# A change to a kernel

A Trainium2 kernel in raw Bass. Each change is traced through the code before it is run; then its result is given, and at the end why.

## The inputs

From the reference program:

~~~python
kernel_name = 'mk_sandwich_d1_jaxref_r4_c83c6a'
~~~

The reference program's inputs, by name, type and shape:

~~~text
L0_attn_x: float32 [1, 4096, 512]
L0_attn_A_log: float32 [512, 16]
L0_attn_D_skip: float32 [512]
L0_attn_W_x: float32 [512, 96]
L0_attn_W_dt: float32 [64, 512]
L0_attn_b_dt: float32 [512]
L0_ffn_gate_w: float32 [512, 8]
L0_ffn_w1: float32 [8, 512, 2048]
L0_ffn_b1: float32 [8, 2048]
L0_ffn_w2: float32 [8, 2048, 512]
L0_ffn_b2: float32 [8, 512]
L0_ffn_wd: float32 [8, 512, 32]
L0_ffn_wu: float32 [8, 32, 512]
L0_ffn_sw1: float32 [512, 2048]
L0_ffn_sb1: float32 [2048]
L0_ffn_sw2: float32 [2048, 512]
L0_ffn_sb2: float32 [512]
L0_ffn_swd: float32 [512, 32]
L0_ffn_swu: float32 [32, 512]
~~~

## The kernel

This version passes the check below. Parts that the changes do not touch are left out, as marked.

~~~python
from contextlib import ExitStack
import concourse.bass as bass
from concourse import mybir
F32 = mybir.dt.float32
F32R = mybir.dt.float32r
I32 = mybir.dt.int32
ALU = mybir.AluOpType
ACT = mybir.ActivationFunctionType
AXX = mybir.AxisListType.X
P = 128
T, D = 4096, 512
NS, RANK = 16, 64
DT = D // P
CH = 512
CT = CH // P
NCH = T // CH
NT = T // P
E, K = 8, 2
CAP = int(T * 1.25 / E)
SLOTS = K * CAP
FF, LR = 4 * D, 32
# ... lines 22 to 27 stand in the diff
    eng.wait_ge(sem, value)
def pass_gate(eng, sem, value, gate):
    after(eng, sem, value)
    eng.sem_inc(gate, 1)
def prepare(nc, sem, const, early, x, A_log, D_skip, W_x, W_dt, b_dt, dt_d, dtx_d, bc_d, xT_d):
    ident, A_neg, eps, Dg = const["ident"], const["A_neg"], const["eps"], const["Dg"]
# ... lines 34 to 36 left out
        def sb(name, shape, dt=F32):
            return ctx.enter_context(nc.sbuf_tensor(name, shape, dt))
        def ring(name, n, shape):
            return [sb(f"{name}{q}", shape) for q in range(n)]
# ... lines 41 to 46 left out
        st, mv = ring("st", 2, [P, CT, 6]), ring("mv", 2, [P, CT, 2])
        sd, rstd, nmr = sb("sd", [P, CT]), ring("rstd", 2, [P, CT]), ring("nmr", 2, [P, CT])
        xpT = ring("xpT", 2, [NX + 1, CH])
        u, w1, low, lg = (sb(n, [P, DT, CH]) for n in ("a_u", "a_w1", "a_low", "a_lg"))
        dt, dx = ring("a_dt", 2, [P, DT, CH]), ring("a_dx", 2, [P, DT, CH])
        psT = [ctx.enter_context(nc.psum_tensor(f"a_psT{q}", [P, CH], F32)) for q in range(2)]
# ... lines 53 to 59 left out
        s_st, s_mv, s_sd, s_neg, s_rs, s_nm = (
            sem(f"a_{n}") for n in ("stats", "meanvar", "var_eps", "minus_mean", "rstd", "nmr"))
        s_xn, s_xT, s_xnT, s_xp, s_xpT, s_z = (
            sem(f"a_{n}") for n in ("normed", "transposed", "xnT", "xp", "xpT", "z"))
# ... lines 64 to 67 left out
        block = ctx.enter_context(nc.Block("prepare"))
# ... lines 69 to 153 left out
            def norm(c):
                act.wait_ge(s_nm, c + 1)
                a, q = xn[c % XR], c % 2
                for t in range(CT):
                    nc.scalar.activation(a[:, t, :], a[:, t, :], ACT.Identity, bias=nmr[q][:, t:t + 1],
                                         scale=rstd[q][:, t:t + 1]).then_inc(s_xn, 1)
# ... lines 160 to 188 left out
            def stats(c):
                q = c % 2
                dve.wait_ge(s_xin[c % XR], (c // XR + 1) * 16)
                for t in range(CT):
                    v.bn_stats(st[q][:, t, :], xn[c % XR][:, t, :]).then_inc(s_st, 1)
                after(dve, s_nm, c - 1)
                dve.wait_ge(s_st, (c + 1) * CT)
                for t in range(CT):
                    v.bn_aggr(mv[q][:, t, :], st[q][:, t, :]).then_inc(s_mv, 1)
# ... lines 198 to 273 left out
    cols = slice(c * CH, (c + 1) * CH)
# ... lines 275 to 279 left out
NU = NS * DT
U_RING, PR_RING = 6, 5
U_LEAD = 5
J = FC + 1
BT = 4
FB = T // (BT * P) - 1
L3 = 3 * LR
# ... lines 287 to 301 left out
def mix(nc, sem, const, early, x, dt_d, dtx_d, bc_d, xT_d, w, ws_d, lgT_d, x1_d, xt_d, sh_d):
    ident, A_neg, mv1, Dg = const["ident"], const["A_neg"], const["mv_x1"], const["Dg"]
# ... lines 304 to 306 left out
    with ExitStack() as ctx:
        def sb(name, shape, dt=F32):
            return ctx.enter_context(nc.sbuf_tensor(name, shape, dt))
# ... lines 310 to 318 left out
        st, mv, st2 = sb("b_st", [P, CT, 6]), sb("b_mv", [P, CT, 2]), sb("b_st2", [P, CT, 6])
        sd, rstd, nmr = sb("b_sd", [P, CT]), sb("b_rstd", [P, CT]), sb("b_nmr", [P, CT])
# ... lines 321 to 323 left out
        Xh, Xl = sb("Xh", [P, DT, CH], F32R), sb("Xl", [P, DT, CH], F32R)
        hh, hl = sb("hhs", [P, HH_RING, CH], F32R), sb("hls", [P, HH_RING, CH], F32R)
        L1h, L1l = sb("sL1h", [P, DT, P], F32R), sb("sL1l", [P, DT, P], F32R)
        L2 = sb("sL2", [L3, D], F32R)
        g0, hh0 = sb("g0", [P, CH]), sb("b_low_h", [L3, CH], F32R)
        b1T, b2bc = sb("sb1T", [P, FC]), sb("sb2bc", [P, D])
        yst = two("ysh", [P, D]) + xn
        psA = [ctx.enter_context(nc.psum_tensor(f"b_psA{q}", [P, CH], F32)) for q in range(2)]
        psY = ctx.enter_context(nc.psum_tensor("b_psY", [P, CT, P], F32))
        psH = ctx.enter_context(nc.psum_tensor("b_psH", [P, CH], F32))
        psS = [ctx.enter_context(nc.psum_tensor(f"b_psS{t}", [P, D], F32)) for t in range(BT)]
        s_c0, s_half = sem("b_carry_zero"), sem("b_minus_half")
        s_dA, s_u, s_h, s_cd, s_pd, s_y, s_yc = (
            sem(f"b_{n}") for n in ("dA", "u", "h", "carry", "hC", "y_added", "pass_added"))
        s_ys, s_st, s_mv, s_sd, s_rs, s_nm, s_yn, s_st2, s_mv1, s_sd2, s_rs2, s_nm2 = (
            sem(f"b_{n}") for n in ("y_out", "stats", "meanvar", "var_eps", "rstd", "nmr", "normed", "stats2",
                                    "meanvar_x1", "var_eps2", "rstd2", "nmr2"))
        s_x1 = [sem(f"b_x1_{q}") for q in range(2)]
        s_neg, s_neg2 = sem("b_minus_mean"), sem("b_minus_mean2")
        s_out = sem("b_x1_stored")
# ... lines 344 to 347 left out
        s_mm1, s_ev, s_g, s_h0a, s_h0, s_hh, s_hl, s_mm2, s_yev = (
            sem(f"b_{n}") for n in ("hidden", "hidden_out", "gelu", "low_rank_hi", "low_rank_h", "h_hi", "h_lo", "mm2",
# ... lines 350 to 356 stand in the diff
        s_stat, s_pad, s_lhi, s_llo, s_l2 = (sem(f"b_{n}") for n in ("static_in", "pad", "low_hi", "low_lo", "low_up"))
        block = ctx.enter_context(nc.Block("mix"))
# ... lines 359 to 412 left out
            def rows(a, c, t):
                return a[c * CH + t * P:c * CH + (t + 1) * P, :]
# ... lines 415 to 473 left out
        def _(act):
# ... lines 475 to 492 left out
            def norm(c, t):
                act.wait_ge(s_nm, c + 1)
                nc.scalar.activation(ys[c % 2][:, t, :], ys[c % 2][:, t, :], ACT.Identity, bias=nmr[:, t:t + 1],
                                     scale=rstd[:, t:t + 1]).then_inc(s_yn, 1)
# ... lines 497 to 557 left out
            for g in range(END):
                s, n, c, k = g // NS, g % NS, g // NU, g % NU
                if g + 2 < UNITS:
# ... lines 561 to 566 stand in the diff
                    take(s - 1)
# ... lines 568 to 588 left out
        def _(dve):
# ... lines 590 to 599 left out
            def weigh(g):
                dve.wait_ge(s_h, g + 1)
                after(dve, s_y, g - PR_RING + 1)
                C_in(dve, g)
                nc.vector.tensor_tensor(pr[g % PR_RING][:, :], psA[g % 2][:, :], C_of(g), ALU.mult)\
                    .then_inc(s_pd, 1)
            def stats(c, t):
                dve.wait_ge(s_ys, (c + 1) * DT)
                nc.vector.bn_stats(st[:, t, :], ys[c % 2][:, t, :]).then_inc(s_st, 1)
# ... lines 609 to 625 left out
            def low_rank_lo(b):
                dve.wait_ge(s_h0a, b + 1)
                third = slice(2 * LR, L3)
                nc.vector.tensor_tensor(hh0[third, :], g0[third, :], hh0[third, :].bitcast(F32), ALU.subtract)\
# ... lines 630 to 641 stand in the diff
                nc.vector.tensor_tensor(L1l[:, :, 0:L3].rearrange("p a (g n) -> p a g n", g=3),
# ... lines 643 to 702 left out
            def residual(c, o):
                pool.wait_ge(s_yn, c * CT + o + 2)
                nc.gpsimd.dma_start(ys[c % 2][:, o:o + 2, :],
                                    x[c * CH + o * P:c * CH + (o + 2) * P, :].rearrange("(t p) d -> p t d", p=P),
                                    accum_op=ALU.add).then_inc(s_x1[o // 2], 16)
# ... lines 708 to 773 left out
            def add(g):
                s, n = g // NS, g % NS
                if n == 0:
                    after(pe, s_ys, s)
                pe.wait_ge(s_pd, g + 1)
                for t in range(CT):
                    last = nc.tensor.matmul(psY[:, t, :], pr[g % PR_RING][:, t * P:(t + 1) * P], ident[:, :],
                                            start=(n == 0 and t == 0), stop=False, is_transpose=True,
                                            skip_group_check=True)
                last.then_inc(s_y, 1)
# ... lines 784 to 845 left out
SB = T // (BT * P)
ST = SLOTS // P
EB = ((0, 2), (2, 4), (6, 4))
# ... lines 849 to 851 left out
FRONT = (2, 6, 10, 14)
# ... lines 853 to 899 stand in the diff
        psT = [ctx.enter_context(nc.psum_tensor(f"c_psT{q}", [P, DT, P], F32)) for q in range(2)]
        psY = [ctx.enter_context(nc.psum_tensor(f"c_psY{t}", [P, D], F32)) for t in range(BT)]
        s_raw = [sem(f"c_raw{q}") for q in range(RING)]
        s_pre = [sem(f"c_shared_w{k}") for k in range(len(GROUPS))]
# ... lines 904 to 910 stand in the diff
            sem(f"c_{n}") for n in ("b1_in", "b1_turned", "b1", "b2", "std", "rstd", "nmr"))
        s_norm, s_T, s_xhi, s_xlo = (sem(f"c_{n}") for n in ("normed", "turned", "x_hi", "x_lo"))
        s_mm1, s_gelu, s_hhi, s_hlo, s_mm2, s_yev = (
            sem(f"c_{n}") for n in ("hidden", "gelu", "h_hi", "h_lo", "mm2", "y_out"))
        s_lT, s_lP, s_lg = (sem(f"c_{n}") for n in ("logits_T", "logits_turned", "logits"))
        s_lin, s_lold = sem("c_old_logits_in"), sem("c_old_logits_turned")
        s_rc, s_v, s_ex, s_cum, s_rows, s_low, s_high, s_add, s_idx = (
            sem(f"c_{n}") for n in ("router_consts", "router_step", "router_exp", "cumulated",
                                    "rows", "low_one_hot", "high_one_hot", "slots_added", "expert_slots"))
        s_cf, s_st = sem("c_counts"), sem("c_slot_tokens")
        s_b1e = sem("c_b1_expert")
        g_sp, g_pool, g_pe, g_act, g_dve = (sem(f"c_gate_{n}") for n in ("sp", "pool", "pe", "act", "dve"))
        block = ctx.enter_context(nc.Block("experts"))
# ... lines 924 to 926 left out
        def shared(b):
            return dict(B=0, t0=0, th=0, n=BT, gathered=False, row=b * BT)
# ... lines 929 to 935 stand in the diff
            r = raw[w_ % RING]
# ... lines 937 to 957 left out
        def first_piece(s):
            return 0 if isinstance(s, int) and s == 0 else s * PIECES - 2 * FC
# ... lines 960 to 966 stand in the diff
                for w_ in pieces_of(j):
# ... lines 968 to 982 left out
            def row_out(b, t):
                q = t % 2
                sp.wait_ge(s_norm, t + 1)
                sp.dma_start(xt_d[bass.ds(b * (BT * P) + t * P, P), :], xrow[q][:, :]).then_inc(s_xts[q], 16)
            def rows(b):
# ... lines 988 to 1003 stand in the diff
            sp.dma_start(raw[1][0:FC, 0:P], w["sb1"].rearrange("(c p) -> c p", p=P)).then_inc(s_bin, 16)
            sp.dma_start(b2bc[:, :], w["sb2"].partition_broadcast(P)).then_inc(s_b2, 16)
            sp.dma_start(graw[:, :, :], w["gate"].rearrange("(a p) e -> p a e", p=P)).then_inc(s_gin, 16)
            for b in range(SB - 1):
                sp.dma_start(old_logits(b), lgT_d[:, b * BT * P:(b + 1) * BT * P]).then_inc(s_lin, 16)
            rows(SB - 1)
            sp.wait_ge(s_bt, 2)
            load_chunk(0, SHARED_W, 0)
# ... lines 1012 to 1030 stand in the diff
            def convert(s, w_, used=None):
# ... lines 1032 to 1040 left out
            def normalise(b, t):
# ... lines 1042 to 1044 left out
                nc.scalar.activation(xrow[t % 2][:, :], xrow[t % 2][:, :], ACT.Identity,
                                     bias=nm1[:, bass.ds(col, 1)], scale=rs1[:, bass.ds(col, 1)]).then_inc(s_norm, 1)
            def x_hi(at, xb, used, t):
                act.wait_ge(s_T, at["t0"] + t + 1)
# ... lines 1049 to 1054 stand in the diff
                    act.wait_ge(s_mm1, G + j + 1)
                    after(act, s_hlo, G + j)
                    if j == 0:
                        nc.scalar.activation(h32[0:L3, 0:n * P], psH[0][0:L3, 0:n * P], ACT.Gelu).then_inc(s_gelu, 1)
                        if logits:
                            nc.scalar.copy(h32[L3:L3 + E, :], psH[0][L3:L3 + E, :]).then_inc(s_lT, 1)
                    else:
                        if logits and j == 1:
                            act.wait_ge(s_lP, at["B"] + 1)
                        nc.scalar.activation(h32[:, 0:n * P], psH[j % 2][:, 0:n * P], ACT.Gelu,
                                             bias=b1[:, j - 1:j]).then_inc(s_gelu, 1)
                    if nxt and j - 1 in FRONT and FRONT.index(j - 1) < nxt[0]["n"]:
# ... lines 1067 to 1072 stand in the diff
                    for j in range(J - TRAIL, J):
                        convert_chunk(wset, j, at)
            nc.scalar.activation(rs1[:, :], mv1[:, :, 1], ACT.Sqrt, bias=eps[:, :]).then_inc(s_sd, 1)
# ... lines 1076 to 1088 left out
            def exponentials():
# ... lines 1090 to 1095 stand in the diff
                def nxt(e_, k):
# ... lines 1097 to 1110 left out
        def _(pool):
            def lows(s, j):
                for w_ in pieces_of(j):
                    _, _, hi, lo, view = piece(SHARED_W, w_)
                    if w_ in (2, 3):
                        hi, view = lo, view[0:LR, :]
                    pool.wait_ge(s_whi, first_piece(s) + w_ + 1)
                    nc.gpsimd.tensor_tensor(lo, view, hi.bitcast(F32), ALU.subtract).then_inc(s_wlo, 1)
            def gather(e, k, t):
                at = expert(e, k)
                pass_gate(pool, s_T, at["t0"] + t - 1, g_pool)
                nc.gpsimd.indirect_dma_start(
                    out=xrow[t % 2][:, :], out_offset=None, in_=xt_d[:, :],
                    in_offset=bass.IndirectOffsetOnAxis(ap=idx[:, EB[k][0] + t:EB[k][0] + t + 1], axis=0),
# ... lines 1125 to 1135 stand in the diff
            pool.wait_ge(s_rc, 4 + E)
            nc.gpsimd.affine_select(out=U[:, :], in_=U[:, :], compare_op=ALU.is_gt, fill=0.0,
                                    base=0, pattern=[[1, P]], channel_multiplier=-1).then_inc(s_rc, 1)
# ... lines 1139 to 1151 left out
            for j in range(J):
                lows(1, j)
# ... lines 1154 to 1172 stand in the diff
        @block.vector
        def _(dve):
            def x_lo(at, xb, t):
                dve.wait_ge(s_xhi, at["t0"] + t + 1)
# ... lines 1177 to 1183 stand in the diff
                    after(dve, s_mm2, G + j - 1 if j >= 2 else G)
                    dve.wait_ge(s_gelu, G + j + 1)
# ... lines 1186 to 1199 left out
                        nc.vector.tensor_copy(lg[:, at["row"]:at["row"] + BT, :],
                                              psH[0][:, 0:BT * E].rearrange("p (t e) -> p t e", e=E)).then_inc(s_lg, 1)
                    if nxt and j - 1 in FRONT and FRONT.index(j - 1) < nxt[0]["n"]:
                        x_lo(*nxt, FRONT.index(j - 1))
                    if extra and j in extra:
# ... lines 1205 to 1214 stand in the diff
                ins.then_inc(s_v, 1)
                dve.wait_ge(s_v, count[0])
# ... lines 1217 to 1258 left out
            def table_rows():
# ... lines 1260 to 1263 left out
                for k in range(K):
# ... lines 1265 to 1272 stand in the diff
                step(v.tensor_scalar(hl_i[:, 0, :, :], row_i, P.bit_length() - 1, None,
                                     ALU.logical_shift_right))
                step(v.tensor_scalar(hl_i[:, 1, :, :], row_i, P - 1, None, ALU.bitwise_and))
# ... lines 1276 to 1282 stand in the diff
                    k, t = g // NT, g % NT
                    after(dve, s_add, g - HOT + 1)
                    v.tensor_scalar(low1[g % HOT], count_f[:, :], hl_f[:, 1, k, t:t + 1], None, ALU.is_equal)\
                        .then_inc(s_low, 1)
# ... lines 1287 to 1295 stand in the diff
            nc.vector.scalar_tensor_tensor(nm1[:, :], mv1[:, :, 0], -1.0, rs1[:, :], ALU.mult, ALU.mult)\
                .then_inc(s_nm, 1)
# ... lines 1298 to 1300 left out
            for q in range(4):
# ... lines 1302 to 1319 stand in the diff
        @block.tensor
        def _(pe):
# ... lines 1322 to 1330 left out
            def products(out, pairs):
                n = 3 * len(pairs)
                i = 0
                for (ah, al), (bh, bl) in pairs:
                    for a, b in ((ah, bh), (ah, bl), (al, bh)):
                        last = nc.tensor.matmul(out, a, b, start=(i == 0), stop=(i == n - 1))
                        i += 1
                return last
            def run(at, xb, s, logits=False, nxt=None, extra=None):
# ... lines 1340 to 1342 left out
                def up(j):
# ... lines 1344 to 1353 left out
                    else:
# ... lines 1355 to 1362 stand in the diff
                        if logits:
                            pe.wait_ge(s_lg, 4)
                    pe.wait_ge(s_hlo, G + j + 1)
# ... lines 1366 to 1404 left out
            def cumulate():
# ... lines 1406 to 1408 left out
                nc.tensor.matmul(psT[0][:, :, :].rearrange("p a b -> p (a b)"), U[:, :], flat, start=True, stop=True)
# ... lines 1410 to 1420 stand in the diff
                run(expert(e, 0), X_OF[0], e + 1, nxt=expert(e, 1))
                run(expert(e, 1), X_OF[1], e + 1, nxt=expert(e, 2))
                run(expert(e, 2), X_OF[2], e + 1, nxt=None if last else expert(e + 1, 0))
# ... lines 1424 to 1534 stand in the diff
            swd="L0_ffn_swd", swu="L0_ffn_swu")
def program(nc, a, out):
    with ExitStack() as ctx:
        def sem(name):
            return ctx.enter_context(nc.semaphore(name))
        def dram(name, shape, dt=F32):
            return nc.dram_tensor(name, shape, dt).ap()
# ... lines 1542 to 1549 stand in the diff
            def tile(name, shape):
                return scans.enter_context(nc.sbuf_tensor(name, shape, F32))
# ... lines 1552 to 1557 left out
            def sem_kept(name):
                kept.append(nc.alloc_semaphore(name=name))
                return kept[-1]
            def sem_of_phase(name):
                own.append(nc.alloc_semaphore(name=name))
# ... lines 1563 to 1566 left out
            prepare(nc, sem_of_phase, const, early, a["x"], a["A_log"], a["D_skip"], a["W_x"], a["W_dt"], a["b_dt"],
                    dt_d, dtx_d, bc_d, xT_d)
# ... lines 1569 to 1581 stand in the diff
    from concourse.bass_utils import run_bass_kernel_spmd
# ... lines 1583 to 1591 left out
~~~

## The check

Each version is built for the chip and then run in the instruction-level simulator with its race detector on. The run must end, and the outputs must be finite and agree with the reference within bounds. A version can fail by a data race, a semaphore race, a deadlock, NaN or inf, wrong values, a read of memory that it has not written, or a refusal by the build. The simulator fills memory that was never written with NaN and refuses most reads of bytes that still belong to an earlier tile. The race detector takes semaphore waits and drains, with what follows from them, as order. Queue order serves between TensorE's matmuls and transposes, except in the row-tile case below; on another engine it does not order a compute instruction's write after an earlier compute instruction's read, whatever the distance. It also counts as data races, when nothing orders them, two engines on one PSUM bank and 32-partition quadrant, reads included; two matmuls from different row tiles of one tiling mode into one bank and quadrant; and two Pool instructions in which different Q7 cores both read or both write the same 16 partitions, the cores being counted from each operand's start partition. A wait on an engine's compute instruction covers its earlier compute instructions. Most reads of SBUF or PSUM bytes last written under another tensor's name are refused, padding included.

## Change 1, to the kernel above

~~~diff
--- before.py
+++ after.py
@@ -22,6 +22,7 @@
 FC = FF // P
 EPS = 1e-5
 TG, NG = 2, NS // 2
+SHARE = 0.2
 def after(eng, sem, value):
     if isinstance(value, int) and value <= 0:
         return
@@ -350,7 +351,7 @@
                                     "shared_out"))
         s_lgs = sem("b_logits_stored")
         s_sh = [sem(f"b_sh_stored{t}") for t in range(BT)]
-        s_bias = sem("b_biases_in")
+        s_bias, s_b02 = sem("b_biases_in"), sem("b_bias_scaled")
         s_wr = [sem(f"b_raw_w_in{k}") for k in range(4)]
         s_wh, s_wl = sem("b_w_hi"), sem("b_w_lo")
         s_whs, s_wls = ([sem(f"b_w_{n}_stored{q}") for q in range(2)] for n in ("hi", "lo"))
@@ -561,6 +562,9 @@
                     decay(g + 2)
                 if g == 6:
                     static_hi()
+                if g == NU:
+                    act.wait_ge(s_bias, 32)
+                    nc.scalar.mul(b2bc[:, :], b2bc[:, :], SHARE).then_inc(s_b02, 1)
                 if g % SPLIT == 2 and g // SPLIT < FC:
                     split_hi(g // SPLIT)
                 if n == 0 and 0 < s <= PASSES:
@@ -630,12 +634,13 @@
                     .then_inc(s_h0, 1)
             def shared_out(b, t):
                 dve.wait_ge(s_mm2, (b + 1) * J)
-                dve.wait_ge(s_bias, 32)
+                dve.wait_ge(s_b02, 1)
                 after(dve, s_sh[t], b * 16)
                 if t >= 2:
                     dve.wait_ge(s_T, min(b + 2, FB) * BT)
                     dve.wait_ge(s_xt[t - 2], min(b + 2, FB) * (BT // 2) * 16)
-                nc.vector.tensor_tensor(yst[t][:, :], psS[t][:, :], b2bc[:, :], ALU.add).then_inc(s_yev, 1)
+                nc.vector.scalar_tensor_tensor(yst[t][:, :], psS[t][:, :], SHARE, b2bc[:, :], ALU.mult, ALU.add)\
+                    .then_inc(s_yev, 1)
             def static_lo():
                 dve.wait_ge(s_stat, 5 * 16)
                 dve.wait_ge(s_lhi, 3)
@@ -853,47 +858,56 @@
 HOT = 4
 PICKED = 4 + 6 * K
 TRAIL = 2
-def experts(nc, sem, const, w, ws_d, lgT_d, x1_d, xt_d, sh_d, y_d):
+Y_TILE = ((0, 1), (2, 3, 0, 1), (2, 3, 0, 1))
+Y_TURN = ((0, 0), (0, 0, 1, 1), (1, 1, 2, 2))
+Y_USES = (3, 3, 2, 2)
+WEIGH_AT = (4, 6, 8, 10)
+def experts(nc, sem, const, w, ws_d, lgT_d, x1_d, xt_d, acc_d, w_d):
     ident, eps, mv1 = const["ident"], const["eps"], const["mv_x1"]
-    wgt, row_g, lg = const["wgt"], const["row_g"], const["lg"]
+    wgt = const["wgt"]
     with ExitStack() as ctx:
         def sb(name, shape, dt=F32, where=ctx):
             return where.enter_context(nc.sbuf_tensor(name, shape, dt))
         W1h, W1l = sb("W1h", [P, FC, DT, P], F32R), sb("W1l", [P, FC, DT, P], F32R)
         W2h, W2l = sb("W2h", [P, FC, D], F32R), sb("W2l", [P, FC, D], F32R)
-        L1h, L1l = sb("L1h", [P, DT, P], F32R), sb("L1l", [P, DT, P], F32R)
+        L1h, L1l = sb("L1h", [P, DT, L3 + E], F32R), sb("L1l", [P, DT, L3 + E], F32R)
         L2 = sb("L2", [L3, D], F32R)
-        X = [(sb(f"X{n}h", [P, DT, r], F32R), sb(f"X{n}l", [P, DT, r], F32R)) for n, r in (("a", 512), ("b", 512))]
+        Xb = (sb("Xbh", [P, DT, 512], F32R), sb("Xbl", [P, DT, 512], F32R))
         h32 = sb("h32", [P, 512])
         hh = [sb(f"hh{q}", [P, 512], F32R) for q in range(2)]
         hl = [sb(f"hl{q}", [P, 512], F32R) for q in range(2)]
         raw = [sb(f"raw{q}", [P, 512]) for q in range(RING)]
         xrow = [sb(f"xrow{q}", [P, D]) for q in range(2)]
-        yst = [sb(f"yst{q}", [P, D]) for q in range(2)]
+        yst = [sb(f"yst{q}", [P, D]) for q in range(4)]
         b2bc = sb("b2bc", [P, D])
         b1T = sb("b1T", [P, (E + 1) * FC])
         b1e = sb("b1e", [P, FC])
-        graw = sb("graw", [P, DT, E])
-        rs1, nm1 = sb("rs1", [P, NT]), sb("nm1", [P, NT])
-        slot_tok = sb("slot_tok", [P, E * ST])
-        idx = sb("idx", [P, ST], I32)
+        slot_g, slot_s = sb("slot_g", [P, E * ST]), sb("slot_s", [P, E * ST])
+        idx, sidx = sb("idx", [P, ST], I32), sb("sidx", [P, ST], I32)
+        wsl = sb("slot_weights", [P, ST])
         rt = ExitStack()
         OH = sb("OH", [P, K, NT, E], F32, rt)
         RA = sb("RA", [P, K, NT, E], F32, rt)
         RB = sb("RB", [P, K, NT, E], F32, rt)
         U, ones = sb("U", [P, P], F32, rt), sb("ones", [P, P], F32, rt)
+        lg = sb("lg", [P, NT, E], F32, rt)
+        graw = sb("graw", [P, DT, E], F32, rt)
+        rs1, nm1 = sb("rs1", [P, NT], F32, rt), sb("nm1", [P, NT], F32, rt)
         m8, r8, w8 = sb("m8", [P, NT], F32, rt), sb("r8", [P, NT], F32, rt), sb("w8", [P, E], F32, rt)
         mx, pos = sb("mx", [P, K, NT], F32, rt), sb("pos", [P, K, NT], F32, rt)
         tok, tok_f = sb("tok", [P, NT], I32, rt), sb("tok_f", [P, NT], F32, rt)
+        spare = sb("spare", [P, E * ST], F32, rt)
         count_i = RA[:, :, :, :].rearrange("p k t e -> p (k t e)").bitcast(I32)[:, 0:P]
         count_f = U
+        weight_rows = ones[0:K * NT, :]
         late = RB[:, 1, :, :].rearrange("p t e -> p (t e)").bitcast(I32)
         row_i = late[:, 0:K * NT].rearrange("p (k t) -> p k t", k=K)
         hl_i = late[:, K * NT:3 * K * NT].rearrange("p (h k t) -> p h k t", h=2, k=K)
         hl_f = RA[:, :, :, :].rearrange("p k t e -> p (k t e)")[:, 0:2 * K * NT]\
             .rearrange("p (h k t) -> p h k t", h=2, k=K)
         rt.close()
-        X.append((sb("Xch", [P, DT, 256], F32R), sb("Xcl", [P, DT, 256], F32R)))
+        Xa = (sb("Xah", [P, DT, 512], F32R), sb("Xal", [P, DT, 512], F32R))
+        X = (Xa, Xb, (sb("Xch", [P, DT, 256], F32R), sb("Xcl", [P, DT, 256], F32R)))
         low1 = [xrow[0][:, k * P:(k + 1) * P] for k in range(HOT)]
         high1 = [xrow[1][:, k * P:k * P + E * ST] for k in range(HOT)]
         psH = [ctx.enter_context(nc.psum_tensor(f"c_psH{q}", [P, 512], F32)) for q in range(2)]
@@ -904,7 +918,10 @@
         s_xrow = [sem(f"c_xrow{q}") for q in range(2)]
         s_xg = [sem(f"c_gathered{q}") for q in range(2)]
         s_xts = [sem(f"c_xt_stored{q}") for q in range(2)]
-        s_yst = [sem(f"c_y_stored{q}") for q in range(2)]
+        s_yst = [sem(f"c_y_added{q}") for q in range(4)]
+        s_wg = [sem(f"c_weights_gathered{k}") for k in range(len(EB))]
+        s_wT, s_wTc, s_wst, s_b2w = (sem(f"c_{n}") for n in ("weights_turned", "weights_rows", "weights_stored", "b2_weighed"))
+        s_spare, s_slots, s_sidx = (sem(f"c_{n}") for n in ("spare_rows", "slot_rows", "scatter_rows"))
         s_whi, s_wlo, s_pad, s_gin, s_ghi, s_glo = (
             sem(f"c_{n}") for n in ("weights_hi", "weights_lo", "pad", "gate_in", "gate_hi", "gate_lo"))
         s_bin, s_bt, s_b1, s_b2, s_sd, s_rs, s_nm = (
@@ -929,7 +946,7 @@
         def expert(e, k):
             o, n = EB[k]
             return dict(B=e * 3 + 1 + k, t0=e * ST + BT + o, th=e * (ST // 2) + (BT + o) // 2, n=n,
-                        gathered=True)
+                        gathered=True, e=e, k=k)
         X_OF = (2, 0, 1)
         def piece(wset, w_):
             W1, W2, WD, WU = wset
@@ -960,7 +977,11 @@
         def first_round(s):
             return 0 if isinstance(s, int) and s == 0 else s * (PIECES // RING) - 2 * FC // RING
         SHARED_W = (w["sw1"], w["sw2"], w["swd"], w["swu"])
-        y_v = y_d.rearrange("(e j p) d -> e p j d", e=E, j=ST)
+        def added(e, i):
+            return (1 + e * Y_USES[i]) * 16
+        def y_free(e, k, t):
+            i = Y_TILE[k][t]
+            return i, (1 + e * Y_USES[i] + Y_TURN[k][t]) * 16
         @block.sync
         def _(sp):
             def load_chunk(s, wset, j):
@@ -988,16 +1009,13 @@
                 for t in range(BT):
                     row_in(b, t)
                     row_out(b, t)
-            def store(at, dest):
-                for t in range(at["n"]):
-                    pass_gate(sp, s_yev, at["t0"] + t + 1, g_sp)
-                    sp.dma_start(dest(t), yst[t % 2][:, :]).then_inc(s_yst[t % 2], 16)
             def store_shared(b):
-                store(shared(b), lambda t: sh_d[bass.ds(b * (BT * P) + t * P, P), :])
-            def store_expert(e, k):
-                store(expert(e, k), lambda t: y_v[bass.ds(e, 1), :, EB[k][0] + t, :].rearrange("o p d -> (o p) d"))
+                for t in range(BT):
+                    sp.wait_ge(s_yev, t + 1)
+                    sp.dma_start(acc_d[b * BT * P + t * P:b * BT * P + (t + 1) * P, :], yst[t][:, :])\
+                        .then_inc(s_yst[t], 16)
             def bias2(e, at):
-                pass_gate(sp, s_yev, at["t0"], g_sp)
+                pass_gate(sp, s_b2w, at["t0"], g_sp)
                 sp.dma_start(b2bc[:, :], w["b2"][bass.ds(e, 1), :].rearrange("o d -> (o d)").partition_broadcast(P))\
                     .then_inc(s_b2, 16)
             sp.dma_start(raw[0][:, 0:P], w["b1"].rearrange("e (c p) -> (e c) p", p=P)).then_inc(s_bin, 16)
@@ -1012,19 +1030,12 @@
             load_pieces(1, weights_of(0))
             store_shared(SB - 1)
             bias2(0, expert(0, 0))
-            store_expert(0, 0)
-            store_expert(0, 1)
-            def steady(e):
+            with sp.Fori(1, E) as e:
                 load_pieces(e + 1, weights_of(e))
-                store_expert(e - 1, 2)
                 bias2(e, expert(e, 0))
-                store_expert(e, 0)
-                store_expert(e, 1)
-            with sp.Fori(1, E) as e:
-                steady(e)
-            store_expert(E - 1, 2)
+            for i in range(4):
+                sp.wait_ge(s_yst[i], added(E, i))
             for q in range(2):
-                sp.wait_ge(s_yst[q], (BT + E * ST) // 2 * 16)
                 sp.wait_ge(s_xts[q], BT // 2 * 16)
         @block.scalar
         def _(act):
@@ -1049,6 +1060,18 @@
                 if used is not None:
                     after(act, s_mm1, used)
                 nc.scalar.copy(X[xb][0][:, :, t * P:(t + 1) * P], psT[t % 2][:, :, :]).then_inc(s_xhi, 1)
+            def weigh_bias(at, t):
+                if at["gathered"]:
+                    e, k = at["e"], at["k"]
+                    i, free = y_free(e, k, t)
+                    pass_gate(act, s_b2, (e + 2) * 16, g_act)
+                    pass_gate(act, s_wg[k], (e + 1) * EB[k][1] * 16, g_act)
+                    pass_gate(act, s_yst[i], free, g_act)
+                    scale = wsl[:, EB[k][0] + t:EB[k][0] + t + 1]
+                else:
+                    i, scale = t, SHARE
+                    act.wait_ge(s_b2, 16)
+                nc.scalar.mul(yst[i][:, :], b2bc[:, :], scale).then_inc(s_b2w, 1)
             def run(at, b1, logits=False, nxt=None, wset=None, extra=None):
                 G, n = at["B"] * J, at["n"]
                 for j in range(J):
@@ -1067,6 +1090,8 @@
                         x_hi(*nxt, FRONT.index(j - 1))
                     if extra and j in extra:
                         extra[j]()
+                    if j in WEIGH_AT and WEIGH_AT.index(j) < n:
+                        weigh_bias(at, WEIGH_AT.index(j))
                     if wset is not None and j >= TRAIL:
                         convert_chunk(wset, j - TRAIL, at)
                 if wset is not None:
@@ -1090,6 +1115,13 @@
                 act.wait_ge(s_v, 2)
                 nc.scalar.activation(lg[:, :, :], lg[:, :, :], ACT.Exp).then_inc(s_ex, 1)
             run(shared(SB - 1), b1T[:, E * FC:], logits=True, wset=1, extra={2: exponentials})
+            act.wait_ge(s_wT, 1)
+            nc.scalar.copy(weight_rows, psT[1][0:K * NT, 0, :]).then_inc(s_wTc, 1)
+            act.wait_ge(s_wTc, 1)
+            for k in range(K):
+                act.dma_start(w_d[k].rearrange("(r p) o -> r (p o)", p=P), weight_rows[k * NT:(k + 1) * NT, :])\
+                    .then_inc(s_wst, 16)
+            act.wait_ge(s_wst, K * 16)
             for t in range(EB[0][1]):
                 x_hi(expert(0, 0), X_OF[0], None, t)
             def expert_blocks(e, last=False):
@@ -1125,11 +1157,38 @@
                     bounds_check=T - 1).then_inc(s_xg[t % 2], 16)
             def slots(e):
                 pass_gate(pool, s_idx, e + 1, g_pool)
+            def gathers(e, k, ts):
+                for t in ts:
+                    gather(e, k, t)
+            def gather_weights(e, k):
+                o, n = EB[k]
+                pass_gate(pool, s_yev, expert(e - 1, k)["t0"] + n, g_pool)
+                for t in range(n):
+                    nc.gpsimd.indirect_dma_start(
+                        out=wsl[:, o + t:o + t + 1], out_offset=None, in_=w_d[(o + t) * P // CAP][:, :],
+                        in_offset=bass.IndirectOffsetOnAxis(ap=idx[:, o + t:o + t + 1], axis=0),
+                        bounds_check=T - 1).then_inc(s_wg[k], 16)
+            def scatter(e, k):
+                at = expert(e, k)
+                if k == 0:
+                    pass_gate(pool, s_sidx, e + 1, g_pool)
+                    for i in range(4):
+                        pass_gate(pool, s_yst[i], added(e, i), g_pool)
+                for t in range(EB[k][1]):
+                    i = Y_TILE[k][t]
+                    pass_gate(pool, s_yev, at["t0"] + t + 1, g_pool)
+                    nc.gpsimd.indirect_dma_start(
+                        out=acc_d[:, :],
+                        out_offset=bass.IndirectOffsetOnAxis(ap=sidx[:, EB[k][0] + t:EB[k][0] + t + 1], axis=0),
+                        in_=yst[i][:, :], in_offset=None, bounds_check=T + SLOTS - 1,
+                        compute_op=ALU.add).then_inc(s_yst[i], 16)
             nc.gpsimd.memzero(L1h[:, :, :]).then_inc(s_pad, 1)
             nc.gpsimd.memzero(L1l[:, :, :]).then_inc(s_pad, 1)
             nc.gpsimd.memset(U[:, :], 1.0).then_inc(s_rc, 1)
             nc.gpsimd.memset(ones[:, :], 1.0).then_inc(s_rc, 1)
-            nc.gpsimd.iota(tok[:, :], [[P, NT]], base=0, channel_multiplier=1).then_inc(s_rc, 1)
+            nc.gpsimd.iota(tok[:, :], [[P, NT]], base=1, channel_multiplier=1).then_inc(s_rc, 1)
+            nc.gpsimd.iota(spare[:, :].bitcast(I32), [[0, E], [P, ST]], base=T + 1, channel_multiplier=1)\
+                .then_inc(s_spare, 1)
             nc.gpsimd.iota(count_i, [[1, P]], base=0, channel_multiplier=0).then_inc(s_rc, 1)
             for e in range(E):
                 nc.gpsimd.memset(w8[:, e:e + 1], float(E - e)).then_inc(s_rc, 1)
@@ -1154,19 +1213,29 @@
             for q in range(2):
                 pool.wait_ge(s_xts[q], BT // 2 * 16)
             slots(0)
-            for t in range(EB[0][1]):
-                gather(0, 0, t)
+            gathers(0, 0, range(2))
+            pool.wait_ge(s_wst, K * 16)
+            gather_weights(0, 0)
+            gathers(0, 1, range(4))
+            gather_weights(0, 1)
             def steady(e, last=False):
-                for k in (1, 2):
-                    for t in range(EB[k][1]):
-                        gather(e, k, t)
-                if last:
-                    return
-                slots(e + 1)
-                for t in range(EB[0][1]):
-                    gather(e + 1, 0, t)
-                for j in range(J):
-                    lows(e + 2, j)
+                gathers(e, 2, range(2))
+                scatter(e, 0)
+                gathers(e, 2, range(2, 4))
+                gather_weights(e, 2)
+                if not last:
+                    slots(e + 1)
+                    gathers(e + 1, 0, range(2))
+                    gather_weights(e + 1, 0)
+                scatter(e, 1)
+                if not last:
+                    for j in range(J):
+                        lows(e + 2, j)
+                    gathers(e + 1, 1, range(2))
+                scatter(e, 2)
+                if not last:
+                    gathers(e + 1, 1, range(2, 4))
+                    gather_weights(e + 1, 1)
             with pool.Fori(0, E - 1) as e:
                 steady(e)
             steady(E - 1, last=True)
@@ -1177,7 +1246,7 @@
                 cols = slice(t * P, (t + 1) * P)
                 nc.vector.tensor_tensor(X[xb][1][:, :, cols], psT[t % 2][:, :, :], X[xb][0][:, :, cols].bitcast(F32),
                                         ALU.subtract).then_inc(s_xlo, 1)
-            def run(at, bias_count, logits=False, nxt=None, extra=None):
+            def run(at, logits=False, nxt=None, extra=None):
                 G, n = at["B"] * J, at["n"]
                 for j in range(J):
                     a = (slice(0, P), slice(0, n * P))
@@ -1205,10 +1274,13 @@
                         for part in extra[j]:
                             part()
                 dve.wait_ge(s_mm2, G + J)
-                dve.wait_ge(s_b2, bias_count)
                 for t in range(n):
-                    after(dve, s_yst[t % 2], (at["th"] + t // 2) * 16)
-                    nc.vector.tensor_tensor(yst[t % 2][:, :], psY[t][:, :], b2bc[:, :], ALU.add).then_inc(s_yev, 1)
+                    dve.wait_ge(s_b2w, at["t0"] + t + 1)
+                    i, scale = t, SHARE
+                    if at["gathered"]:
+                        i, scale = Y_TILE[at["k"]][t], wsl[:, EB[at["k"]][0] + t:EB[at["k"]][0] + t + 1]
+                    nc.vector.scalar_tensor_tensor(yst[i][:, :], psY[t][:, :], scale, yst[i][:, :], ALU.mult, ALU.add)\
+                        .then_inc(s_yev, 1)
             count = [0]
             def step(ins):
                 count[0] += 1
@@ -1265,8 +1337,6 @@
                     step(v.tensor_scalar(row[:, k, :], mx[:, k, :], -float(SLOTS), float(E * SLOTS + k * CAP),
                                          ALU.mult, ALU.add))
                 step(v.tensor_tensor(row, row, pos[:, :, :], ALU.add))
-                step(v.tensor_tensor(far, row, keep, ALU.mult))
-                step(v.tensor_copy(row_g[:, :, :], far))
                 step(v.tensor_scalar(far, keep, -float(E * SLOTS), float(E * SLOTS), ALU.mult, ALU.add))
                 step(v.tensor_tensor(far, far, row, ALU.add))
                 step(v.tensor_copy(row_i, far))
@@ -1276,7 +1346,11 @@
                 v.tensor_copy(hl_f[:, :, :, :], hl_i[:, :, :, :]).then_inc(s_rows, 1)
             def expert_slots(e):
                 pass_gate(dve, s_T, expert(e, 0)["t0"], g_dve)
-                v.tensor_copy(idx[:, :], slot_tok[:, bass.ds(e * ST, ST)]).then_inc(s_idx, 1)
+                v.tensor_copy(idx[:, :], slot_g[:, bass.ds(e * ST, ST)]).then_inc(s_idx, 1)
+            def scatter_rows(e):
+                for i in range(4):
+                    pass_gate(dve, s_yst[i], added(e, i), g_dve)
+                v.tensor_copy(sidx[:, :], slot_s[:, bass.ds(e * ST, ST)]).then_inc(s_sidx, 1)
             def find_slots():
                 dve.wait_ge(s_rows, 1)
                 for g in range(K * NT):
@@ -1287,9 +1361,17 @@
                     v.tensor_scalar(high1[g % HOT], count_f[:, 0:E * ST], hl_f[:, 0, k, t:t + 1], tok_f[:, t:t + 1],
                                     ALU.is_equal, ALU.mult).then_inc(s_high, 1)
                 dve.wait_ge(s_add, K * NT)
-                v.tensor_copy(slot_tok[:, :], psT[0][:, 0, 0:E * ST]).then_inc(s_st, 1)
+                found = psT[0][:, 0, 0:E * ST]
+                v.tensor_scalar(slot_g[:, :], found, -1.0, 0.0, ALU.add, ALU.max).then_inc(s_st, 1)
                 dve.wait_ge(s_st, 1)
                 expert_slots(0)
+                dve.wait_ge(s_spare, 1)
+                v.tensor_copy(spare[:, :], spare[:, :].bitcast(I32)).then_inc(s_slots, 1)
+                dve.wait_ge(s_slots, 1)
+                v.scalar_tensor_tensor(spare[:, :], found, 0.0, spare[:, :], ALU.is_equal, ALU.mult).then_inc(s_slots, 1)
+                dve.wait_ge(s_slots, 2)
+                v.scalar_tensor_tensor(slot_s[:, :], found, -1.0, spare[:, :], ALU.add, ALU.add).then_inc(s_slots, 1)
+                dve.wait_ge(s_slots, 3)
             dve.wait_ge(s_sd, 1)
             nc.vector.reciprocal(rs1[:, :], rs1[:, :]).then_inc(s_rs, 1)
             dve.wait_ge(s_rs, 1)
@@ -1302,18 +1384,18 @@
                 n = len(range(q, SB - 1, 4))
                 nc.vector.tensor_copy(lg[:, :, :].rearrange("p (i q t) e -> p q i (t e)", q=4, t=BT)[:, q, 0:n, :],
                                       psY[q][:, 0:n * BT * E].rearrange("p (i x) -> p i x", i=n)).then_inc(s_lg, 1)
-            run(shared(SB - 1), 16, logits=True, extra={
+            run(shared(SB - 1), logits=True, extra={
                 1: (less_max,), 4: (probabilities,), 5: (lambda: pick(0),), 6: (lambda: pick(1),),
                 9: (totals, lambda: sums(0)), 10: (lambda: sums(1),), 11: (places,), 12: (table_rows,)})
             find_slots()
             for t in range(EB[0][1]):
                 x_lo(expert(0, 0), X_OF[0], t)
             def expert_blocks(e, last=False):
-                run(expert(e, 0), (e + 2) * 16, nxt=(expert(e, 1), X_OF[1]))
-                run(expert(e, 1), (e + 2) * 16, nxt=(expert(e, 2), X_OF[2]))
+                run(expert(e, 0), nxt=(expert(e, 1), X_OF[1]), extra={12: (lambda: scatter_rows(e),)})
+                run(expert(e, 1), nxt=(expert(e, 2), X_OF[2]))
                 if not last:
                     expert_slots(e + 1)
-                run(expert(e, 2), (e + 2) * 16, nxt=None if last else (expert(e + 1, 0), X_OF[0]))
+                run(expert(e, 2), nxt=None if last else (expert(e + 1, 0), X_OF[0]))
             with dve.Fori(0, E - 1) as e:
                 expert_blocks(e)
             expert_blocks(E - 1, last=True)
@@ -1355,8 +1437,9 @@
                         wh, wl = W1h[:, j - 1, :, :], W1l[:, j - 1, :, :]
                     if logits and j == 2:
                         pe.wait_ge(s_lg, 5)
-                    products(psH[j % 2][:, cols], [((wh[:, d, :], wl[:, d, :]), (Xh[:, d, cols], Xl[:, d, cols]))
-                                                   for d in range(DT)]).then_inc(s_mm1, 1)
+                    out = psH[j % 2][0:L3 + E if j == 0 else P, cols]
+                    products(out, [((wh[:, d, :], wl[:, d, :]), (Xh[:, d, cols], Xl[:, d, cols]))
+                                   for d in range(DT)]).then_inc(s_mm1, 1)
                 def down(j):
                     if j == 0:
                         after(pe, s_yev, at["t0"])
@@ -1410,11 +1493,15 @@
                 nc.tensor.matmul(psT[1][:, :, :].rearrange("p a b -> p (a b)"), ones[:, :], flat,
                                  start=True, stop=True).then_inc(s_cum, 1)
             run(shared(SB - 1), 1, 0, logits=True, extra={8: cumulate})
+            pe.wait_ge(s_rows, 1)
+            nc.tensor.transpose(psT[1][0:K * NT, 0, :], wgt[:, :, :].rearrange("p k t -> p (k t)"), ident[:, :])\
+                .then_inc(s_wT, 1)
             for g in range(K * NT):
                 pe.wait_ge(s_low, g + 1)
                 pe.wait_ge(s_high, g + 1)
                 nc.tensor.matmul(psT[0][:, 0, 0:E * ST], low1[g % HOT], high1[g % HOT],
                                  start=(g == 0), stop=(g == K * NT - 1)).then_inc(s_add, 1)
+            pe.wait_ge(s_wTc, 1)
             for t in range(EB[0][1]):
                 turn(expert(0, 0), t)
             def expert_blocks(e, last=False):
@@ -1424,111 +1511,70 @@
             with pe.Fori(0, E - 1) as e:
                 expert_blocks(e)
             expert_blocks(E - 1, last=True)
-def combine(nc, sem, const, x1_d, sh_d, y_d, out):
-    wgt, row_g, eps = const["wgt"], const["row_g"], const["eps"]
-    N, G = 6, 2
+def tail(nc, sem, const, x1_d, acc_d, out):
+    eps = const["eps"]
+    G = 2
     NG = NT // G
     with ExitStack() as ctx:
-        def ring(name, *shape):
-            return [ctx.enter_context(nc.sbuf_tensor(f"d_{name}{q}", [P, G, *shape], F32)) for q in range(N)]
-        y0, y1, shr, x1r = ring("y0", D), ring("y1", D), ring("sh", D), ring("x1", D)
-        st, mv, sd, rs, nm = ring("st", 6), ring("mv", 2), ring("sd"), ring("rs"), ring("nm")
-        s_g0, s_g1, s_l, s_o = ([sem(f"d_{n}{q}") for q in range(N)]
-                                for n in ("first_gathered", "second_gathered", "loaded", "stored"))
-        s_a, s_b, s_c, s_st, s_mv, s_sd, s_rs, s_nm, s_n, s_x = (
-            sem(f"d_{n}") for n in ("w0y0", "w1y1", "sum", "stats", "meanvar", "std", "rstd", "nmr", "normed", "x2"))
-        block = ctx.enter_context(nc.Block("combine"))
+        def tiles(name, *shape):
+            return [ctx.enter_context(nc.sbuf_tensor(f"d_{name}{g}", [P, G, *shape], F32)) for g in range(NG)]
+        y, x1r = tiles("y", D), tiles("x1", D)
+        st, mv, sd, rs, nm = tiles("st", 6), tiles("mv", 2), tiles("sd"), tiles("rs"), tiles("nm")
+        s_y, s_x1 = ([sem(f"d_{n}{g}") for g in range(NG)] for n in ("sum_in", "x1_in"))
+        s_out = sem("d_stored")
+        s_st, s_mv, s_sd, s_rs, s_nm, s_n, s_x = (
+            sem(f"d_{n}") for n in ("stats", "meanvar", "std", "rstd", "nmr", "normed", "x2"))
+        block = ctx.enter_context(nc.Block("tail"))
+        def rows(a, g):
+            return a[g * G * P:(g + 1) * G * P, :].rearrange("(t p) d -> p t d", p=P)
         @block.sync
         def _(sp):
-            def rows(a, g):
-                return a[g * G * P:(g + 1) * G * P, :].rearrange("(t p) d -> p t d", p=P)
-            def store(g):
-                sp.wait_ge(s_x, (g + 1) * G)
-                sp.dma_start(rows(out, g), y0[g % N][:, :, :]).then_inc(s_o[g % N], 16)
             for g in range(NG):
-                q = g % N
-                after(sp, s_x, (g - N + 1) * G)
-                sp.dma_start(shr[q][:, :, :], rows(sh_d, g)).then_inc(s_l[q], 16)
-                sp.dma_start(x1r[q][:, :, :], rows(x1_d, g)).then_inc(s_l[q], 16)
-                if g >= N - 2:
-                    store(g - N + 2)
-            for g in range(NG - N + 2, NG):
-                store(g)
-            for q in range(N):
-                sp.wait_ge(s_o[q], len(range(q, NG, N)) * 16)
+                sp.dma_start(y[g][:, :, :], rows(acc_d, g)).then_inc(s_y[g], 16)
+                sp.dma_start(x1r[g][:, :, :], rows(x1_d, g)).then_inc(s_x1[g], 16)
         @block.gpsimd
         def _(pool):
             for g in range(NG):
-                q = g % N
-                after(pool, s_o[q], g // N * 16)
-                for k, (dst, s_g) in enumerate(((y0, s_g0), (y1, s_g1))):
-                    for t in range(G):
-                        nc.gpsimd.indirect_dma_start(
-                            out=dst[q][:, t, :], out_offset=None, in_=y_d[:, :],
-                            in_offset=bass.IndirectOffsetOnAxis(ap=row_g[:, k, g * G + t:g * G + t + 1], axis=0),
-                            bounds_check=E * SLOTS - 1).then_inc(s_g[q], 16)
+                pool.wait_ge(s_x, (g + 1) * G)
+                pool.dma_start(rows(out, g), y[g][:, :, :]).then_inc(s_out, 16)
+            pool.wait_ge(s_out, NG * 16)
         @block.scalar
         def _(act):
-            def weigh(g):
-                q = g % N
-                act.wait_ge(s_g0[q], (g // N + 1) * G * 16)
-                for t in range(G):
-                    nc.scalar.mul(y0[q][:, t, :], y0[q][:, t, :], wgt[:, 0, g * G + t:g * G + t + 1]).then_inc(s_a, 1)
-            def norm(g):
-                q = g % N
+            for g in range(NG):
                 act.wait_ge(s_mv, (g + 1) * G)
-                nc.scalar.activation(sd[q][:, :], mv[q][:, :, 1], ACT.Sqrt, bias=eps[:, :]).then_inc(s_sd, 1)
+                nc.scalar.activation(sd[g][:, :], mv[g][:, :, 1], ACT.Sqrt, bias=eps[:, :]).then_inc(s_sd, 1)
                 act.wait_ge(s_nm, g + 1)
                 for t in range(G):
-                    nc.scalar.activation(y0[q][:, t, :], y0[q][:, t, :], ACT.Identity, bias=nm[q][:, t:t + 1],
-                                         scale=rs[q][:, t:t + 1]).then_inc(s_n, 1)
-            for g in range(NG):
-                weigh(g)
-                if g >= 1:
-                    norm(g - 1)
-            norm(NG - 1)
+                    nc.scalar.activation(y[g][:, t, :], y[g][:, t, :], ACT.Identity, bias=nm[g][:, t:t + 1],
+                                         scale=rs[g][:, t:t + 1]).then_inc(s_n, 1)
         @block.vector
         def _(dve):
             v = nc.vector
-            def add(g):
-                q = g % N
-                dve.wait_ge(s_g1[q], (g // N + 1) * G * 16)
+            def stats(g):
+                dve.wait_ge(s_y[g], 16)
                 for t in range(G):
-                    dve.wait_ge(s_a, g * G + t + 1)
-                    v.scalar_tensor_tensor(y0[q][:, t, :], y1[q][:, t, :], wgt[:, 1, g * G + t:g * G + t + 1],
-                                           y0[q][:, t, :], ALU.mult, ALU.add).then_inc(s_b, 1)
-                dve.wait_ge(s_l[q], (g // N + 1) * 32)
-                for t in range(G):
-                    dve.wait_ge(s_b, g * G + t + 1)
-                    v.scalar_tensor_tensor(y0[q][:, t, :], shr[q][:, t, :], 0.2, y0[q][:, t, :], ALU.mult, ALU.add)\
-                        .then_inc(s_c, 1)
-                for t in range(G):
-                    dve.wait_ge(s_c, g * G + t + 1)
-                    v.bn_stats(st[q][:, t, :], y0[q][:, t, :]).then_inc(s_st, 1)
+                    v.bn_stats(st[g][:, t, :], y[g][:, t, :]).then_inc(s_st, 1)
                 for t in range(G):
                     dve.wait_ge(s_st, g * G + t + 1)
-                    v.bn_aggr(mv[q][:, t, :], st[q][:, t, :]).then_inc(s_mv, 1)
+                    v.bn_aggr(mv[g][:, t, :], st[g][:, t, :]).then_inc(s_mv, 1)
             def scale(g):
-                q = g % N
                 dve.wait_ge(s_sd, g + 1)
-                v.reciprocal(rs[q][:, :], sd[q][:, :]).then_inc(s_rs, 1)
+                v.reciprocal(rs[g][:, :], sd[g][:, :]).then_inc(s_rs, 1)
                 dve.wait_ge(s_rs, g + 1)
-                v.scalar_tensor_tensor(nm[q][:, :], mv[q][:, :, 0], -1.0, rs[q][:, :], ALU.mult, ALU.mult)\
+                v.scalar_tensor_tensor(nm[g][:, :], mv[g][:, :, 0], -1.0, rs[g][:, :], ALU.mult, ALU.mult)\
                     .then_inc(s_nm, 1)
             def residual(g):
-                q = g % N
+                dve.wait_ge(s_x1[g], 16)
                 for t in range(G):
                     dve.wait_ge(s_n, g * G + t + 1)
-                    v.tensor_tensor(y0[q][:, t, :], y0[q][:, t, :], x1r[q][:, t, :], ALU.add).then_inc(s_x, 1)
-            for g in range(NG):
-                add(g)
-                if g >= 1:
+                    v.tensor_tensor(y[g][:, t, :], y[g][:, t, :], x1r[g][:, t, :], ALU.add).then_inc(s_x, 1)
+            for g in range(NG + 2):
+                if g < NG:
+                    stats(g)
+                if 1 <= g <= NG:
                     scale(g - 1)
                 if g >= 2:
                     residual(g - 2)
-            scale(NG - 1)
-            residual(NG - 2)
-            residual(NG - 1)
 _INS = dict(x="L0_attn_x", A_log="L0_attn_A_log", D_skip="L0_attn_D_skip", W_x="L0_attn_W_x", W_dt="L0_attn_W_dt",
             b_dt="L0_attn_b_dt", gate="L0_ffn_gate_w", w1="L0_ffn_w1", b1="L0_ffn_b1", w2="L0_ffn_w2", b2="L0_ffn_b2",
             wd="L0_ffn_wd", wu="L0_ffn_wu", sw1="L0_ffn_sw1", sb1="L0_ffn_sb1", sw2="L0_ffn_sw2", sb2="L0_ffn_sb2",
@@ -1542,8 +1588,8 @@
         dt_d, dtx_d = dram("dt_d", (DT, P, T)), dram("dtx_d", (DT, P, T))
         bc_d, xT_d = dram("bc_d", (2 * NS, T)), dram("xT_d", (DT, P, T))
         ws_d, lgT_d = dram("ws_d", (2 * FC, P, 2, D)), dram("lgT_d", (E, T))
-        x1_d, xt_d, sh_d = dram("x1_d", (T, D)), dram("xt_d", (T, D)), dram("sh_d", (T, D))
-        y_d = dram("y_d", (E * SLOTS, D))
+        x1_d, xt_d, acc_d = dram("x1_d", (T, D)), dram("xt_d", (T, D)), dram("acc_d", (T + SLOTS, D))
+        w_d = [dram(f"w{k}_d", (T, 1)) for k in range(K)]
         const = {n: ctx.enter_context(nc.sbuf_tensor(n, s, d)) for n, s, d in (
             ("ident", [P, P], F32), ("eps", [P, 1], F32), ("mv_x1", [P, NT, 2], F32))}
         with ExitStack() as scans:
@@ -1569,13 +1615,12 @@
             nc.clear_and_free_semaphores(own)
             nc.all_engine_barrier()
             own = []
-            mix(nc, sem_of_phase, const, early, a["x"], dt_d, dtx_d, bc_d, xT_d, a, ws_d, lgT_d, x1_d, xt_d, sh_d)
+            mix(nc, sem_of_phase, const, early, a["x"], dt_d, dtx_d, bc_d, xT_d, a, ws_d, lgT_d, x1_d, xt_d, acc_d)
             nc.clear_and_free_semaphores(own + kept)
             nc.all_engine_barrier()
-        for n, s, d in (("wgt", [P, K, NT], F32), ("row_g", [P, K, NT], I32), ("lg", [P, NT, E], F32)):
-            const[n] = ctx.enter_context(nc.sbuf_tensor(n, s, d))
-        experts(nc, sem, const, a, ws_d, lgT_d, x1_d, xt_d, sh_d, y_d)
-        combine(nc, sem, const, x1_d, sh_d, y_d, out)
+        const["wgt"] = ctx.enter_context(nc.sbuf_tensor("wgt", [P, K, NT], F32))
+        experts(nc, sem, const, a, ws_d, lgT_d, x1_d, xt_d, acc_d, w_d)
+        tail(nc, sem, const, x1_d, acc_d, out)
 def kernel(**inputs):
     import numpy as np
     import concourse.bacc as bacc
~~~

### Trace

1. Inventory, in diff order.
- `SHARE`; `s_b02` in `mix`; ACT scales `b2bc` at `g == NU`; `shared_out` multiplies `psS` by `SHARE`.
- `experts` takes `acc_d`, `w_d`; `L1h`/`L1l` narrow to 104 columns; four `yst`; new `slot_g`, `slot_s`, `sidx`, `wsl`; `lg`, `graw`, `rs1`, `nm1`, `spare` go into `rt`; `Xa` moves after `rt.close()`.
- New `s_yst[4]`, `s_wg`, `s_wT`, `s_wTc`, `s_wst`, `s_b2w`, `s_spare`, `s_slots`, `s_sidx`.
- SP stores shared rows only. ACT gains `weigh_bias` and the weight rows. Pool gains `gather_weights` and `scatter`. DVE gains `scatter_rows`, spare rows and a scaled epilogue. PE turns `wgt`.
- `combine` becomes `tail`; DRAM gains `acc_d` with T + SLOTS rows, and `w_d`.

2. Is `b2bc` in `mix` scaled before use? ACT waits `s_bias` 32 and increments `s_b02`; DVE waits 1 before each read. The output is 0.2*psS + 0.2*b2. The old factor 0.2 in `combine` is gone, so it is applied once.

3. Constants: CAP = 640, SLOTS = 1280, ST = 10, NT = 32, E*ST = 80. `w_d[(o + t) * P // CAP]` gives 0 for slot tiles 0 to 4 and 1 for 5 to 9. The transposed `wgt` takes 64 partitions and 128 columns of `psT[1]`, inside its bank. `pe.wait_ge(s_rows, 1)` follows DVE's reads of the sums, and `pe.wait_ge(s_wTc, 1)` precedes the next turn. `weight_rows` lies in `ones`, whose last matmul read precedes `s_wT`.

4. Does `Xa` run over live `rt` bytes? The last shared block uses xb = 1, and expert (0,0) uses index 2. `Xa` is first written for (0,1) inside run(0,0). That run follows DVE's `find_slots`, whose last read of `spare` is covered by `s_slots` 3, since run(0,0) needs DVE's `x_lo`. ACT itself waits `s_wst` before going on. No overlap is found among the printed users.

5. Output ring. Tiles 0 and 1 have three uses per expert, 2 and 3 have two: `Y_USES` agrees. At e = 0, `y_free(0,1,2)` is tile 0, (1+0+1)*16 = 32: the shared store plus scatter (0,0) tile 0. `y_free(0,2,2)` is tile 0 at 48. At e = 3, `added(3,0)` is 160, which is 1 + 9 uses. At the end, `added(8,0)` = 400 and `added(8,2)` = 272. The counts close.

6. Could this deadlock? ACT's weigh of (e,1) tile 2 at j = 8 needs scatter (e,0). Pool issues that after `gathers(e, 2, range(2))`, whose `s_T` bounds are (e,1)'s turns in run(e,0). Scatter (e,0) needs only run(e,0)'s `s_yev` and `scatter_rows(e)` at j = 12. The gathers for tiles 2 and 3 of (e,2) follow and need turns from run(e,1) at its early steps. No cycle shows.

7. `sidx` reuse: `scatter_rows(e)` waits for all four `s_yst` at `added(e, i)`, so every scatter of expert e-1 has ended. Scatters of one expert name distinct tokens plus spare rows T + slot, assuming distinct first and second picks; the picking lines are omitted. Expert e's first scatter waits for the earlier ones, as the Trainium skill requires in its DMA page for accumulates to the same bytes.

8. Empty slots: found = 0 gives `slot_g` = 0, and `slot_s` = -1 + T + 1 + slot, in bounds up to 5375. The accumulate reads rows T and above of `acc_d`. `store_shared` and `mix` store only token rows. Who fills those spare rows? No printed line does. Such a read would meet NaN; nothing of it reaches `tail`, which reads rows below T. It is a second possible failure (E or G), met where slots are empty, probably the later slot tiles of each rank.

9. `idx` reuse: who guards it now? DVE's writer is
`pass_gate(dve, s_T, expert(e, 0)["t0"], g_dve)` then `v.tensor_copy(idx[:, :], slot_g[...])`.
Feature gathers are safe: a turned tile implies its gather is complete. But `idx` has new readers, in `gather_weights`:
`in_offset=bass.IndirectOffsetOnAxis(ap=idx[:, o + t:o + t + 1], axis=0)`, completing on `s_wg[k]`.
DVE never waits on `s_wg`; only ACT does, in `weigh_bias`, reaching DVE through `s_b2w`.

10. Take e = 0, k by k. Weights (0,0): ACT weighs in run(0,0), DVE's epilogue waits `s_b2w`, so they are ordered before `expert_slots(1)`. Weights (0,1): ACT weighs in run(0,1), DVE's epilogue of run(0,1) waits for it; ordered. Weights (0,2): Pool order is `gathers(0,2,0..1)`, `scatter(0,0)`, `gathers(0,2,2..3)`, `gather_weights(0,2)`. ACT waits `s_wg[2]` only from j = 4 of run(0,2). DVE calls `expert_slots(1)` between run(0,1) and run(0,2).

11. Is there an indirect chain? The wait for `expert_slots(1)` is `s_T` >= t0(1,0) = 14, all of (0,2) turned. That includes the gather of (0,2) tile 3, issued before the four weight gathers. The epilogue of run(0,1) also waits `s_b2w` for (0,1), which covers `s_wg[1]` and scatter (0,0), both earlier on Pool than `gather_weights(0,2)`. `scatter(0,1)` and `lows` come after it but feed later work: scatter (0,1) itself needs the `s_yev` DVE gives before writing `idx`, which orders nothing back. Pool's `slots(1)` waits for the new `idx`, but that is read-after-write only. So the read of `idx[:, 6:10]` by `gather_weights(0,2)` and DVE's overwrite have no order. The same recurs for e = 1 to 6; the last expert writes no new `idx`.

12. Could timing hide it? Pool usually issues the weight gathers soon after tile 3 is gathered, while run(0,1) still has work, so values would often be right. The detector judges by waits, not by distance. Earlier DMA completion says nothing of a later DMA.

13. `tail`: each group has its own tiles and load semaphores; SP waits for all scatters before the experts block ends. `s_x` at (g+1)*2 precedes each store. Nothing found.

14. Ranking: the unordered overwrite of `idx` against the last block's weight gathers is a write-after-read gap on every schedule, first met near the end of run(0,1), before scatter (0,1) can touch spare rows of the later slot tiles. The unwritten spare rows come second. The expected failure is a data race on `idx`.

Verdict before the run: it fails with a data race (chance of passing: 17 in 100).

### Result

The version failed with a data race.

~~~text
PsumBankConflict: PSUM bank conflict (core 0): PE WRITE(c_psT0) and the earlier DVE READ(c_psT0) both use PSUM bank 2, partitions 0-31, and nothing orders them: the earlier instruction is DVE instruction #1564 and engine PE is only synchronized with DVE instructions through #1561.
Prior Instruction I-19846 : DVE TensorScalarPtr wait:S[c_slot_rows]>=2 out=[dt.float32@slot_s_set:[[80, 128], [1, 80]]] in=[dt.float32@c_psT0_set:[[512, 128], [1, 80]], -1, dt.float32@spare_set:[[80, 128], [1, 80]]] op0=AluOpType.add reverse0=False op1=AluOpType.add reverse1=False apply_transpose=False is_tensor_scalar_addr=False is_scalar_tensor_tensor=True is_tensor_tensor_scan=False negate_second_output=False  update:S[c_slot_rows]++1
Current Instruction I-21359 :  PE Matmult wait:S[c_x_lo]>=3 out=[dt.float32@c_psT0_set:[[512, 128], [1, 128]]] in=[dt.float32@ident_set:[[128, 128], [1, 128]], dt.float32@xrow0_set:[[512, 128], [1, 128]]] start_tensor_calc=True stop_tensor_calc=True is_transpose=True tile_size=(128, 128) tile_position=(0, 0) 
~~~

## Trying a fix

The current PE instruction, whose `c_x_lo` >= 3 is its own wait, is the transpose of `xrow0` by `turn(expert(0, 0), 0)` into `psT[0]`. DVE #1564, whose `c_slot_rows` >= 2 is its own wait, writes `slot_s` from `found`, the same PSUM. Counted back, #1563 is the `is_equal`, #1562 the `spare` copy and #1561 `expert_slots(0)`. PE's order reaches only #1561, likely through `s_idx` and the gather. The change added two later reads of `found`. PE must wait for `s_slots` 3; its turn is the overwriter, so the wait belongs there and leaves the gathers' early start. The same slip, a new reader missed by an old overwriter, is at `idx` (steps 9 to 11): `expert_slots` must also wait for the previous expert's `s_wg[2]`.

~~~diff
--- before.py
+++ after.py
@@ -1347,4 +1347,5 @@
             def expert_slots(e):
                 pass_gate(dve, s_T, expert(e, 0)["t0"], g_dve)
+                pass_gate(dve, s_wg[2], e * EB[2][1] * 16, g_dve)
                 v.tensor_copy(idx[:, :], slot_g[:, bass.ds(e * ST, ST)]).then_inc(s_idx, 1)
             def scatter_rows(e):
@@ -1503,4 +1504,5 @@
                                  start=(g == 0), stop=(g == K * NT - 1)).then_inc(s_add, 1)
             pe.wait_ge(s_wTc, 1)
+            pe.wait_ge(s_slots, 3)
             for t in range(EB[0][1]):
                 turn(expert(0, 0), t)
~~~

`s_slots` 3 covers both late reads of `found`, and DVE reaches it without the turn. `s_wg[2]` grows by 64 per expert; Pool issues those gathers before `slots(e + 1)`, so the new wait closes no cycle, and later increments follow it through `s_idx`. Space is unchanged. The main risk is hidden: empty slots accumulate onto rows T and above of `acc_d`, which no printed line writes, as step 8 feared. A refusal there would be a separate fault. Chance of passing: 56 in 100.

The patched version stopped with an error in the simulator.

~~~text
RuntimeError: Attempt to update semaphore #135 c_y_added0 in software dma but it must start at 0 and instead its value is 16
~~~

### A second try, on top of the first

The first fault is gone: the run got past PE's turn, and another fault now shows. The message says that a software DMA updates `c_y_added0`, which must start at 0 but holds 16. That 16 is `store_shared`'s store of `yst[0]`, issued from SP; the updater is Pool's `scatter` of tile 0. The change made both count on `s_yst`, hence the 1 in `added` and `y_free`. The repair needs a semaphore for SP's writes, scatter counts from 0, and both waits kept: ACT's before it rewrites `yst`, Pool's before it accumulates. One semaphore serves, since ACT's `s_b2` wait already needs an SP DMA issued after all four stores. The scatter's target also needs starting values: no printed line writes rows T and above (step 8), so SP fills them from finite `x1_d`, on the same count.

~~~diff
--- before.py
+++ after.py
@@ -920,4 +920,5 @@
         s_xts = [sem(f"c_xt_stored{q}") for q in range(2)]
         s_yst = [sem(f"c_y_added{q}") for q in range(4)]
+        s_ysh = sem("c_shared_stored")
         s_wg = [sem(f"c_weights_gathered{k}") for k in range(len(EB))]
         s_wT, s_wTc, s_wst, s_b2w = (sem(f"c_{n}") for n in ("weights_turned", "weights_rows", "weights_stored", "b2_weighed"))
@@ -979,8 +980,8 @@
         SHARED_W = (w["sw1"], w["sw2"], w["swd"], w["swu"])
         def added(e, i):
-            return (1 + e * Y_USES[i]) * 16
+            return e * Y_USES[i] * 16
         def y_free(e, k, t):
             i = Y_TILE[k][t]
-            return i, (1 + e * Y_USES[i] + Y_TURN[k][t]) * 16
+            return i, (e * Y_USES[i] + Y_TURN[k][t]) * 16
         @block.sync
         def _(sp):
@@ -1014,5 +1015,6 @@
                     sp.wait_ge(s_yev, t + 1)
                     sp.dma_start(acc_d[b * BT * P + t * P:b * BT * P + (t + 1) * P, :], yst[t][:, :])\
-                        .then_inc(s_yst[t], 16)
+                        .then_inc(s_ysh, 16)
+                sp.dma_start(acc_d[T:T + SLOTS, :], x1_d[0:SLOTS, :]).then_inc(s_ysh, 16)
             def bias2(e, at):
                 pass_gate(sp, s_b2w, at["t0"], g_sp)
@@ -1065,4 +1067,5 @@
                     e, k = at["e"], at["k"]
                     i, free = y_free(e, k, t)
+                    act.wait_ge(s_ysh, (BT + 1) * 16)
                     pass_gate(act, s_b2, (e + 2) * 16, g_act)
                     pass_gate(act, s_wg[k], (e + 1) * EB[k][1] * 16, g_act)
@@ -1172,4 +1175,5 @@
                 at = expert(e, k)
                 if k == 0:
+                    pool.wait_ge(s_ysh, (BT + 1) * 16)
                     pass_gate(pool, s_sidx, e + 1, g_pool)
                     for i in range(4):
~~~

Only Pool's scatters now increment `s_yst`, from 0; the final counts are 384 for tiles 0 and 1 and 256 for 2 and 3. Waits for `s_ysh` at 80 cover four stores and the fill, all issued before `bias2(0)`, so no cycle is added. One semaphore more is held. The fill only reads `x1_d`, and `tail` never reads the spare rows. The remaining risk is that no scatter has yet run: repeated targets, later races or values may still fail. Chance of passing: 66 in 100.

The patched version passed the check.

The run confirms the two orders and the separate count together, in the simulator and not on a chip; no hunk was tested alone. The patches cure both reported faults. "needs starting values" is unproven: no run refused the spare rows, and `tail` never reads them. "PE must wait" is too strong, since DVE could read `psT[0]` once and continue from SBUF. PE's first turn now waits for DVE's slot steps, and ACT's first weighing of an expert tile for all five SP writes.

## Why change 1 failed

The Trainium skill's PSUM page and the check agree that two engines on one bank and quadrant need an order, reads included. The kernel before the change read the slot table in `psT[0]` once, into `slot_tok`, and waited `s_st` before `expert_slots(0)`, so the release of the gather covered that read.

The second fault rests on another rule. The skill's DMA page gives a DMA a dedicated semaphore, which must be 0 at its first DMA use, and the simulator enforces this for a software DMA. Before the change `s_yst` was incremented by SP's stores alone.

On a chip the PSUM gap is the same. By the skill's PSUM page an overlap raises `PSUM_COLLISION` and spoils the read, and an earlier transpose would replace the slot table. Whether the gather's latency hides it is not run.

The trace in hindsight. The failure was foreseen, but by a wrong cause: `idx` against `gather_weights`, not `psT[0]`. Step 3 followed only `psT[1]`; no step followed the later reads of `found`. Step 14's "The expected failure is a data race on `idx`" is false: the reported conflict comes at the first turn of expert (0,0), before run(0,0). The `idx` gap of steps 9 to 11 stands in the printed code. The patched version closes it with `pass_gate(dve, s_wg[2], e * EB[2][1] * 16, g_dve)`, 64 at e = 1; its own failure was not run. Step 5's "The counts close" holds as arithmetic, but it passed over SP and Pool sharing `s_yst`, which stopped the second run. Step 8's spare rows are filled in the patched version; the second run stopped at its first scatter. Step 7 left the picks to omitted lines.

To carry over. When a change adds reads of a PSUM tile, place each one against the increment that, through other engines, releases the next matmul or transpose into that bank. A read added after that increment needs its own order, even if the first read is covered. When a change moves a buffer's output to software DMA, give those DMAs a semaphore that still holds 0 at the first of them, so that no store from another queue has raised it.
